# A change to a kernel

A Trainium2 kernel in Tile for eight cores. Each change is traced through the code before it is run; then its result is given, and at the end why.

## The inputs

From the reference program:

~~~python
kernel_name = 'mk_prb_d1_jaxref_r8_cf0fcd'
_drawn_inputs = setup_float32
def setup_float32(seed: int=0):
    np.random.seed(seed)
    _w = jnp.asarray
    def _L0_attn_setup():
        import jax, jax.numpy as jnp
        import numpy as np
        N_HEAD = 16
        NEG_INF = jnp.finfo(jnp.float32).min
        key = jax.random.key(0)
        k1, k2, k3, k4 = jax.random.split(key, 4)
        B, T, C = (4, 256, 128)
        x = jax.random.normal(k1, (B, T, C), dtype=jnp.float32)
        w_attn = jax.random.normal(k2, (C, 3 * C), dtype=jnp.float32) * C ** (-0.5)
        w_proj = jax.random.normal(k3, (C, C), dtype=jnp.float32) * C ** (-0.5)
        decay_raw = jax.random.normal(k4, (N_HEAD,), dtype=jnp.float32)
        return {'x': x, 'w_attn': w_attn, 'w_proj': w_proj, 'decay_raw': decay_raw}
    _L0_attn_in = _L0_attn_setup()
    def _L0_ffn_setup():
        import jax, jax.numpy as jnp
        import numpy as np
        B, T, D = (2, 256, 128)
        E, DFF, TOPK = (8, 512, 2)
        TEMPERATURE = 1.0
        key = jax.random.key(0)
        k_x, k_w1, k_w2, k_r = jax.random.split(key, 4)
        x = jax.random.normal(k_x, (B, T, D), dtype=jnp.float32)
        W1 = jax.random.normal(k_w1, (E, DFF, D), dtype=jnp.float32) * 0.02
        W2 = jax.random.normal(k_w2, (E, D, DFF), dtype=jnp.float32) * 0.02
        Wr = jax.random.normal(k_r, (E, D), dtype=jnp.float32) * 0.02
        return {'x': x, 'W1': W1, 'W2': W2, 'Wr': Wr}
    _L0_ffn_in = _L0_ffn_setup()
    _d = {'L0_attn_x': _L0_attn_in['x'], 'L0_attn_w_attn': _L0_attn_in['w_attn'], 'L0_attn_w_proj': _L0_attn_in['w_proj'], 'L0_attn_decay_raw': _L0_attn_in['decay_raw'], 'L0_ffn_W1': _L0_ffn_in['W1'], 'L0_ffn_W2': _L0_ffn_in['W2'], 'L0_ffn_Wr': _L0_ffn_in['Wr']}
    _x0 = _d['L0_attn_x']
    _d['L0_attn_x'] = jax.random.normal(jax.random.fold_in(jax.random.key(0), 1), (8, 512, 128), dtype=_x0.dtype)
    del _x0
    return _d
def setup_float32(seed=0):
    import zlib
    import numpy as np
    out = dict(_drawn_inputs(seed))
    spreads = {}
    factors = {}
    for name, (base, spread) in spreads.items():
        noise = np.random.default_rng([zlib.crc32(name.encode()), seed]).standard_normal(out[name].shape)
        drawn = base * np.exp(spread * noise) if base else spread * noise
        out[name] = jnp.asarray(drawn.astype(out[name].dtype))
    for name, factor in factors.items():
        out[name] = (out[name] * factor).astype(out[name].dtype)
    return out
def setup_inputs():
    return {k: jnp.asarray(v).astype(jnp.bfloat16) for k, v in setup_float32(0).items()}
~~~

## The kernel

This version passes the check below.

~~~python
import concourse.bass as bass
import concourse.tile as tile
from concourse import mybir
from concourse.libnrt import PhysicalAddress, get_dma_mask_from_physical, logical_to_physical_core_id
from concourse.masks import make_identity
F32 = mybir.dt.float32
BF16 = mybir.dt.bfloat16
ACT = mybir.ActivationFunctionType
ALU = mybir.AluOpType
AX = mybir.AxisListType
GROUP = [list(range(8))]
POOL, DVE, ACTE, PE = mybir.EngineType.Pool, mybir.EngineType.DVE, mybir.EngineType.Activation, mybir.EngineType.PE
CAP = 112
def input_shard_spec():
    all8 = ("core_a", "core_b", "hbm")
    return {
        "L0_attn_x": (all8, None, None),
        "L0_ffn_W1": (all8, None, None),
        "L0_ffn_W2": (all8, None, None),
        "L0_attn_decay_raw": (all8,),
    }
def kernel(tc, ins, outs):
    nc = tc.nc
    x_d, wa_d, wp_d = ins["L0_attn_x"], ins["L0_attn_w_attn"], ins["L0_attn_w_proj"]
    dec_d, w1_d, w2_d, wr_d = ins["L0_attn_decay_raw"], ins["L0_ffn_W1"], ins["L0_ffn_W2"], ins["L0_ffn_Wr"]
    out_d = outs[0]
    SCALE = float(8 ** -0.5)
    with tc.sbuf_pool(name="const", bufs=1) as cp, \
         tc.sbuf_pool(name="work", bufs=3) as wk, \
         tc.psum_pool(name="big", bufs=2) as pbig, \
         tc.psum_pool(name="acc", bufs=2) as pacc, \
         tc.psum_pool(name="yps", bufs=1) as pyp, \
         tc.tile_pool(name="dram", bufs=1, space=bass.MemoryType.DRAM) as dp, \
         tc.manual_schedule(engines={POOL, DVE, ACTE, PE}):
        nc.scalar.preload_act_table_set("natural_log_exp_and_others")
        x = cp.tile([128, 4, 128], BF16, name="x")
        nc.sync.dma_start(out=x[:], in_=x_d[0].rearrange("(p t) d -> p t d", t=4))
        dec = cp.tile([128, 2], BF16, name="dec")
        nc.scalar.dma_start(out=dec[:], in_=dec_d[:].unsqueeze(0).to_broadcast([128, 2]))
        wa = cp.tile([128, 384], BF16, name="wa")
        nc.sync.dma_start(out=wa[:], in_=wa_d[:, :])
        w1 = cp.tile([128, 4, 128], BF16, name="w1")
        nc.sync.dma_start(out=w1[:], in_=w1_d[0].rearrange("(t p) d -> p t d", p=128))
        w2 = cp.tile([128, 512], BF16, name="w2")
        nc.sync.dma_start(out=w2[:], in_=w2_d[0])
        wr = cp.tile([8, 128], BF16, name="wr")
        nc.sync.dma_start(out=wr[:], in_=wr_d[:, :])
        wp = cp.tile([128, 128], BF16, name="wp")
        nc.sync.dma_start(out=wp[:], in_=wp_d[:, :])
        dist = cp.tile([128, 512], F32, name="dist")
        nc.gpsimd.iota(dist[:], pattern=[[1, 512]], base=0, channel_multiplier=-1,
                       allow_small_or_imprecise_dtypes=True)
        ident = cp.tile([128, 128], BF16, name="ident")
        make_identity(nc, ident[:])
        hmask = cp.tile([128, 16], F32, name="hmask")
        nc.gpsimd.memset(hmask[:], 1.0)
        nc.gpsimd.affine_select(out=hmask[:], in_=hmask[:], compare_op=ALU.is_ge, fill=0.0, base=0,
                                pattern=[[-8, 16]], channel_multiplier=1)
        nc.gpsimd.affine_select(out=hmask[:], in_=hmask[:], compare_op=ALU.is_ge, fill=0.0, base=7,
                                pattern=[[8, 16]], channel_multiplier=-1)
        ones = cp.tile([128, 128], BF16, name="ones")
        nc.gpsimd.memset(ones[:], 1.0)
        tri = cp.tile([128, 128], BF16, name="tri")
        nc.gpsimd.affine_select(out=tri[:], in_=ones[:], compare_op=ALU.is_ge, fill=0.0, base=0,
                                pattern=[[1, 128]], channel_multiplier=-1)
        va = cp.tile([128, 4, 16, 9], BF16, name="va")
        nc.gpsimd.memset(va[:], 1.0)
        nc.vector.tensor_scalar(dist[:], dist[:], 0.0, None, op0=ALU.max)
        lg = cp.tile([128, 512], F32, name="lg")
        nc.scalar.activation(lg[:], dist[:], ACT.Ln, bias=1.0)
        sp = cp.tile([128, 2], F32, name="sp")
        sp2 = cp.tile([128, 2], F32, name="sp2")
        sp3 = cp.tile([128, 2], F32, name="sp3")
        dcy = cp.tile([128, 2], F32, name="dcy")
        tmine = [cp.tile([128, 512], BF16, name=f"tmine{j}") for j in range(2)]
        toep = [cp.tile([128, 8, 512], BF16, name=f"toep{j}") for j in range(2)]
        wmine = cp.tile([128, 1024], BF16, name="wmine")
        wall = cp.tile([128, 8, 1024], BF16, name="wall")
        every = cp.tile([128, 8, 512], BF16, name="every")
        st = cp.tile([128, 4, 6], F32, name="st")
        mv = cp.tile([128, 4, 2], F32, name="mv")
        for t in range(4):
            nc.vector.bn_stats(st[:, t, :], x[:, t, :])
        for t in range(4):
            nc.vector.bn_aggr(mv[:, t, :], st[:, t, :])
        ve = cp.tile([128, 4], F32, name="ve")
        nc.vector.tensor_scalar(ve[:], mv[:, :, 1], 1e-5, None, op0=ALU.add)
        nc.vector.scalar_tensor_tensor(sp[:], dec[:], -1.0, dec[:], op0=ALU.mult, op1=ALU.min)
        lnv = cp.tile([128, 4], F32, name="lnv")
        nc.scalar.activation(lnv[:], ve[:], ACT.Ln)
        rstd = cp.tile([128, 4], F32, name="rstd")
        nc.scalar.activation(rstd[:], lnv[:], ACT.Exp, scale=-0.5)
        nc.scalar.activation(sp2[:], sp[:], ACT.Exp)
        nc.scalar.activation(sp3[:], sp2[:], ACT.Ln, bias=1.0)
        xn = cp.tile([128, 4, 128], BF16, name="xn")
        for t in range(4):
            nc.vector.tensor_scalar(xn[:, t, :], x[:, t, :], mv[:, t, 0:1], rstd[:, t:t + 1],
                                    op0=ALU.subtract, op1=ALU.mult)
        nc.vector.scalar_tensor_tensor(dcy[:], dec[:], 0.0, sp3[:], op0=ALU.max, op1=ALU.add)
        def decay_table(j):
            u = wk.tile([128, 512], F32, name="u")
            nc.scalar.activation(u[:], lg[:], ACT.Ln, bias=1.0, scale=dcy[:, j:j + 1])
            nc.scalar.activation(tmine[j][:], u[:], ACT.Exp, scale=-1.0)
            nc.gpsimd.affine_select(out=tmine[j][:, 0:128], in_=tmine[j][:, 0:128],
                                    compare_op=ALU.is_ge, fill=0.0, base=0,
                                    pattern=[[1, 128]], channel_multiplier=-1)
        decay_table(0)
        pt = pacc.tile([128, 1024], BF16, name="acc")
        for f in range(4):
            nc.tensor.transpose(pt[:, f * 128:(f + 1) * 128], w1[:, f, :], ident[:])
        for f in range(4):
            nc.tensor.transpose(pt[:, 512 + f * 128:512 + (f + 1) * 128], w2[:, f * 128:(f + 1) * 128], ident[:])
        pxt = pacc.tile([128, 512], BF16, name="acc")
        for t in range(4):
            nc.tensor.transpose(pxt[:, t * 128:(t + 1) * 128], xn[:, t, :], ident[:])
        xnT = cp.tile([128, 512], BF16, name="xnT")
        nc.vector.tensor_copy(xnT[:].rearrange("d (p t) -> d t p", t=4), pxt[:].rearrange("d (t p) -> d t p", t=4))
        xnT4 = xnT[:].rearrange("d (p t) -> d t p", t=4)
        ps = pbig.tile([128, 2, 512], F32, name="big")
        nc.tensor.matmul(ps[:, 0, :], wa[:, 128:256], xnT[:], start=True, stop=True)
        nc.tensor.matmul(ps[:, 1, :], wa[:, 0:128], xnT[:], start=True, stop=True)
        kT = cp.tile([128, 512], BF16, name="kT")
        nc.vector.tensor_copy(kT[:], ps[:, 0, :])
        qT = cp.tile([128, 512], BF16, name="qT")
        nc.scalar.copy(qT[:], ps[:, 1, :])
        heads = [2 * i + j for j in range(2) for i in range(8)]
        km = {}
        def mask_k(n):
            for h in heads[n:n + 2]:
                km[h] = cp.tile([128, 512], BF16, name=f"km{h}")
                nc.vector.tensor_scalar(km[h][:], kT[:], hmask[:, h:h + 1], None, op0=ALU.mult)
        mask_k(0)
        decay_table(1)
        nc.scalar.copy(wmine[:], pt[:])
        SH = {}
        yp = [pyp.tile([128, 2, 16, 9], F32, name=f"yp{i}") for i in range(2)]
        e_of, p_of = {}, {}
        def score(q, n):
            hs = heads[4 * q:4 * q + 4]
            s = pbig.tile([128, 2, 512], F32, name="big")
            if n < 4:
                for jj in range(2):
                    h = hs[2 * (n // 2) + jj]
                    if n % 2 == 0:
                        nc.tensor.matmul(s[:, jj, :], km[h][:, 0:128], qT[:], start=True, stop=True)
                    else:
                        nc.tensor.matmul(s[:, jj, 0:384], km[h][:, 128:256], qT[:, 128:512], start=True, stop=True)
                        nc.tensor.matmul(s[:, jj, 384:512], km[h][:, 384:512], qT[:, 384:512], start=True, stop=True)
            else:
                for jj in range(4):
                    nc.tensor.matmul(s[:, jj // 2, (jj % 2) * 256:(jj % 2) * 256 + 256], km[hs[jj]][:, 256:384],
                                     qT[:, 256:512], start=True, stop=True)
            e = wk.tile([128, 2, 512], BF16, name="e", bufs=8)
            nc.scalar.activation(e[:], s[:], ACT.Exp, scale=SCALE)
            e_of[q, n] = e
        def weigh(q, n):
            tp = toep[q // 2]
            e = e_of[q, n]
            p = wk.tile([128, 2, 512], BF16, name="p", bufs=12)
            p_of[q, n] = p
            i0 = 4 * (q % 2) + 2 * (n // 2)
            if n == 4:
                i0 = 4 * (q % 2)
                nc.vector.tensor_tensor(p[:].rearrange("p a (b c) -> p (a b) c", b=2), e[:].rearrange("p a (b c) -> p (a b) c", b=2),
                                        tp[:, i0:i0 + 4, 0:256], op=ALU.mult)
            elif n % 2 == 0:
                nc.vector.tensor_tensor(p[:], e[:], tp[:, i0:i0 + 2, :], op=ALU.mult)
            else:
                nc.vector.tensor_tensor(p[:, :, 0:384], e[:, :, 0:384], tp[:, i0:i0 + 2, 0:384], op=ALU.mult)
                nc.vector.tensor_tensor(p[:, :, 384:512], e[:, :, 384:512], tp[:, i0:i0 + 2, 0:128], op=ALU.mult)
        def attend(q, i):
            h = heads[4 * q + i]
            pa, pb, pc = p_of[q, 2 * (i // 2)], p_of[q, 2 * (i // 2) + 1], p_of[q, 4]
            jj = i % 2
            for qt in range(4):
                for ki in range(qt + 1):
                    d = (qt - ki) * 128
                    if ki == 0:
                        lt = pa[:, jj, d:d + 128]
                    elif ki == 1:
                        lt = pb[:, jj, d:d + 128]
                    elif ki == 2:
                        lt = pc[:, i // 2, (i % 2) * 256 + d:(i % 2) * 256 + d + 128]
                    else:
                        lt = pb[:, jj, 384:512]
                    nc.tensor.matmul(yp[qt // 2][:, qt % 2, h, :], lt, va[:, ki, h, :], start=(ki == 0), stop=(ki == qt))
        def v_proj():
            pv = pacc.tile([128, 4, 128], F32, name="acc")
            for t in range(4):
                nc.tensor.matmul(pv[:, t, :], xnT[:, t * 128:(t + 1) * 128], wa[:, 256:384], start=True, stop=True)
            nc.vector.tensor_copy(va[:, :, :, 0:8], pv[:].rearrange("p t (h d) -> p t h d", h=16))
        iot = cp.tile([128, 8, CAP], BF16, name="iot")
        iop = cp.tile([128, 1], F32, name="iop")
        lgt = cp.tile([128, 4, 8], F32, name="lgt")
        mk = cp.tile([128, 4, 8], BF16, name="mk")
        gate = cp.tile([128, 4, 8], BF16, name="gate")
        posm = cp.tile([128, 4, 8], BF16, name="posm")
        G = [cp.tile([128, 8, CAP], BF16, name=f"G{t}") for t in range(4)]
        GT = cp.tile([128, 4, 8, 128], BF16, name="GT")
        posb = cp.tile([128, 4, 8, 128], BF16, name="posb")
        xg = [cp.tile([128, 8, CAP], BF16, name=f"xg{q}") for q in range(2)]
        gsl = cp.tile([128, 2, 8], F32, name="gsl")
        pos_d = dp.tile([32, 128], BF16, name="pos_d")
        def route_logits():
            pw = pacc.tile([128, 8], BF16, name="acc")
            nc.tensor.transpose(pw[:], wr[:], ident[0:8, 0:8])
            wrT = cp.tile([128, 8], BF16, name="wrT")
            nc.vector.tensor_copy(wrT[:], pw[:])
            plg = pacc.tile([128, 4, 8], F32, name="acc")
            for t in range(4):
                nc.tensor.matmul(plg[:, t, :], xnT4[:, t, :], wrT[:], start=True, stop=True)
            nc.vector.tensor_copy(lgt[:], plg[:])
        def route_top2():
            m8 = cp.tile([128, 4, 8], F32, name="m8")
            for t in range(4):
                nc.vector.max(m8[:, t, :], lgt[:, t, :])
            el = cp.tile([128, 4, 8], F32, name="el")
            nc.vector.tensor_tensor(mk[:], lgt[:], m8[:, :, 1:2].to_broadcast([128, 4, 8]), op=ALU.is_ge)
            nc.vector.tensor_tensor(el[:], lgt[:], m8[:, :, 0:1].to_broadcast([128, 4, 8]), op=ALU.subtract)
            SH["el"] = el
        def route_pos():
            pp = pacc.tile([128, 2, 2, 8], F32, name="acc")
            nc.tensor.matmul(pp[:].rearrange("p q t e -> p (q t e)"), tri[:], mk[:].rearrange("p t e -> p (t e)"), start=True, stop=False)
            nc.tensor.matmul(pp[:, :, 1, :], ones[:], mk[:].rearrange("p (q t) e -> p q t e", q=2)[:, :, 0, :], start=False, stop=True)
            nc.vector.tensor_tensor(posm[:], pp[:].rearrange("p q t e -> p (q t) e"), mk[:], op=ALU.mult)
            ptp = pacc.tile([32, 128], BF16, name="acc")
            nc.tensor.transpose(ptp[:], posm[:].rearrange("p t e -> p (t e)"), ident[:])
            pst = cp.tile([32, 128], BF16, name="pst")
            nc.vector.tensor_copy(pst[:], ptp[:])
            nc.sync.dma_start(out=pos_d[:], in_=pst[:])
            nc.sync.dma_start(out=posb[0:CAP].rearrange("p t e k -> p (t e k)"),
                              in_=pos_d[:].rearrange("a b -> (a b)").unsqueeze(0).to_broadcast([CAP, 4096]))
        def route_gate():
            el = SH["el"]
            ee = cp.tile([128, 4, 8], F32, name="ee")
            nc.scalar.activation(ee[:], el[:], ACT.Exp)
            nc.vector.tensor_tensor(ee[:], ee[:], mk[:], op=ALU.mult)
            gs = cp.tile([128, 4], F32, name="gs")
            nc.vector.reduce_sum(gs[:], ee[:], axis=AX.X)
            gr = cp.tile([128, 4], F32, name="gr")
            nc.vector.reciprocal(gr[:], gs[:])
            nc.vector.tensor_tensor(gate[:], ee[:], gr[:].unsqueeze(2).to_broadcast([128, 4, 8]), op=ALU.mult)
        def make_g(t):
            nc.vector.tensor_tensor(G[t][:], iot[:], posm[:, t, :].unsqueeze(2).to_broadcast([128, 8, CAP]), op=ALU.is_equal)
        def make_gt(t):
            nc.vector.tensor_scalar(GT[0:CAP, t], posb[0:CAP, t], iop[0:CAP, 0:1], None, op0=ALU.is_equal)
        def gather(q, half):
            pg = pacc.tile([128, 4, CAP], F32, name="acc")
            for k in range(2):
                t = 2 * q + k
                nc.tensor.matmul(pg[:], xn[:, t, :], G[t][:, 4 * half:4 * half + 4, :], start=(k == 0), stop=(k == 1))
            nc.vector.tensor_copy(xg[q][:, 4 * half:4 * half + 4, :], pg[:])
        def slot_gates():
            pgs = pacc.tile([CAP, 2, 8], F32, name="acc")
            for q in range(2):
                for e in range(8):
                    for k in range(2):
                        t = 2 * q + k
                        nc.tensor.matmul(pgs[:, q, e:e + 1], G[t][:, e, :], gate[:, t, e:e + 1], start=(k == 0), stop=(k == 1))
            nc.vector.tensor_copy(gsl[0:CAP], pgs[:])
        steps = [(q, n) for q in range(4) for n in range(5)]
        between = {
            0: [lambda: mask_k(2), v_proj, route_logits, route_top2],
            1: [route_pos, route_gate, lambda: weigh(0, 0)],
            2: [lambda: mask_k(4)], 3: [lambda: mask_k(6)], 6: [lambda: mask_k(8)], 8: [lambda: mask_k(10)],
            10: [lambda: gather(0, 0)], 11: [lambda: mask_k(12), lambda: gather(0, 1)], 13: [lambda: mask_k(14)],
            14: [lambda: gather(1, 0)], 15: [lambda: gather(1, 1)], 16: [lambda: make_gt(0), slot_gates],
            17: [lambda: make_gt(1)], 18: [lambda: make_gt(2)], 19: [lambda: make_gt(3)],
        }
        weighed = {0: [], 1: []}
        LAGW, todo_w = 2, []
        with tc.collective(replica_groups=GROUP, shared_outs=[toep[0][:], toep[1][:], wall[:]], sems=3) as cc:
            inc = [cc.remote_dma_broadcast_einops(toep[j][:], tmine[j][:], remote_sem=cc.sems[j], repeat="R p f -> S p R f") for j in range(2)]
            inc.append(cc.remote_dma_broadcast_einops(wall[:], wmine[:], remote_sem=cc.sems[2], repeat="R p f -> S p R f"))
            nc.gpsimd.iota(iot[:], pattern=[[0, 8], [1, CAP]], base=1, channel_multiplier=0, allow_small_or_imprecise_dtypes=True)
            nc.gpsimd.iota(iop[:], pattern=[[0, 1]], base=1, channel_multiplier=1, allow_small_or_imprecise_dtypes=True)
            nc.gpsimd.memset(every[:], 0.0)
            cc.wait_inc(cc.sems[0], inc[0], acquire=[toep[0][:]])
            done = set([(0, 0)])
            for i, (q, n) in enumerate(steps):
                score(q, n)
                for f in between.get(i, []):
                    f()
                if i == 1:
                    make_g(0)
                    make_g(1)
                    cc.wait_inc(cc.sems[1], inc[1], acquire=[toep[1][:]])
                    make_g(2)
                    make_g(3)
                    cc.wait_inc(cc.sems[2], inc[2], acquire=[wall[:]])
                if i >= 1:
                    a = steps[i - 1]
                    if a not in done:
                        weigh(*a)
                        done.add(a)
                if i >= 6 and (i - 6) % 5 < 4:
                    attend((i - 6) // 5, (i - 6) % 5)
            weigh(3, 4)
        units = [(q, i) for q in range(2) for i in range(4)]
        h_of, y_of = {}, {}
        def up(u):
            q, i = units[u]
            ph = pbig.tile([128, 2, 512], F32, name="big")
            for k in range(2):
                e = 2 * i + k
                for f in range(4):
                    nc.tensor.matmul(ph[:, k, f * CAP:(f + 1) * CAP], wall[:, e, f * 128:(f + 1) * 128], xg[q][:, e, :], start=True, stop=True)
            ht = wk.tile([128, 2, 4 * CAP], BF16, name="ht")
            nc.scalar.activation(ht[:], ph[:, :, 0:4 * CAP], ACT.Silu)
            h_of[u] = ht
        def down(u):
            q, i = units[u]
            py = pacc.tile([128, 2, 128], F32, name="acc")
            for k in range(2):
                e = 2 * i + k
                for f in range(4):
                    nc.tensor.matmul(py[0:CAP, k, :], h_of[u][:, k, f * CAP:(f + 1) * CAP],
                                     wall[:, e, 512 + f * 128:512 + (f + 1) * 128], start=(f == 0), stop=(f == 3))
            ys = wk.tile([128, 2, 128], BF16, name="ys")
            nc.vector.tensor_tensor(ys[0:CAP], py[0:CAP], gsl[0:CAP, q, 2 * i:2 * i + 2].unsqueeze(2).to_broadcast([CAP, 2, 128]), op=ALU.mult)
            y_of[u] = ys
        up(0)
        for i in range(4):
            attend(3, i)
        up(1)
        yn = cp.tile([128, 4, 16, 8], BF16, name="yn")
        rl = cp.tile([128, 4, 16], F32, name="rl")
        for i in range(2):
            nc.vector.reciprocal(rl[:, 2 * i:2 * i + 2, :], yp[i][:, :, :, 8])
            for k in range(2):
                t = 2 * i + k
                nc.vector.tensor_tensor(yn[:, t], yp[i][:, k, :, 0:8], rl[:, t, :].unsqueeze(2).to_broadcast([128, 16, 8]), op=ALU.mult)
        down(0)
        pyt = pacc.tile([128, 512], BF16, name="acc")
        for t in range(4):
            nc.tensor.transpose(pyt[:, t * 128:(t + 1) * 128], yn[:, t].rearrange("p h d -> p (h d)"), ident[:])
        ynT = cp.tile([128, 512], BF16, name="ynT")
        nc.vector.tensor_copy(ynT[:], pyt[:])
        pf = pyp.tile([128, 4, 128], F32, name="yp0")
        nc.tensor.matmul(pf[:].rearrange("p t d -> p (t d)"), ident[:], x[:].rearrange("p t d -> p (t d)"), start=True, stop=False, skip_group_check=True)
        up(2)
        down(1)
        for t in range(4):
            nc.tensor.matmul(pf[:, t, :], ynT[:].rearrange("c (p t) -> c t p", t=4)[:, t, :], wp[:], start=False, stop=False, skip_group_check=True)
        def combine(u):
            q, i = units[u]
            for k in range(2):
                e = 2 * i + k
                for t in (2 * q, 2 * q + 1):
                    nc.tensor.matmul(pf[:, t, :], GT[0:CAP, t, e, :], y_of[u][0:CAP, k, :], start=False, stop=(e == 7), skip_group_check=True)
        combine(0)
        for u in range(2, 8):
            if u + 1 < 8:
                up(u + 1)
            down(u)
            combine(u - 1)
        combine(7)
        omine = cp.tile([128, 4, 128], BF16, name="omine")
        nc.vector.tensor_copy(omine[:], pf[:])
        with tc.collective(replica_groups=GROUP, shared_outs=[every[:]], sems=1) as cc:
            for arm in tc.SwitchCoreId([mybir.EngineType.Pool]):
                rank = arm.logical % 8
                base = arm.logical - rank
                phys = [logical_to_physical_core_id(base % 128 + r, arm.node_id_4 & 1, trn_type="TRN2") for r in range(8)]
                masks = [get_dma_mask_from_physical(phys[r], phys[0]) for r in range(8)]
                if rank:
                    to = PhysicalAddress.from_phys(phys[0])
                    cc.remote_dma(every[:, rank, :], omine[:].rearrange("p t d -> p (t d)"), remote_sem=cc.sems[0],
                                  pid=to.pnc, routing_id=to.rid, dma_engine_mask=masks[rank])
                else:
                    cc.wait_entry_barrier(synchronizes=[every[:]])
                    cc.wait_inc(cc.sems[0], sum(bin(m).count("1") for m in masks[1:]), acquire=[every[:, 1:, :]])
        nc.scalar.dma_start(out=out_d[0].rearrange("(p t) d -> p (t d)", t=4), in_=omine[:].rearrange("p t d -> p (t d)"))
        nc.sync.dma_start(out=out_d[1:8].rearrange("b (p t) d -> p b (t d)", t=4), in_=every[:, 1:, :])
~~~

## The check

Each version is built for the chip and then run in the instruction-level simulator with its race detector on. The run must end, and the outputs must be finite and agree with the reference within bounds. A version can fail by a data race, a semaphore race, a deadlock, NaN or inf, wrong values, a read of memory that it has not written, or a refusal by the build. The simulator fills memory that was never written with NaN and refuses most reads of bytes that still belong to an earlier tile. Tile gives a tile its slot at its first write; tiles of one tag take their slots in the order in which the code first writes them, while other ready work may be reordered; a deadlock over slots is found when the kernel is built.

## Change 1, to the kernel above

~~~diff
--- before.py
+++ after.py
@@ -1,3 +1,4 @@
+from contextlib import ExitStack
 import concourse.bass as bass
 import concourse.tile as tile
 from concourse import mybir
@@ -47,6 +48,13 @@
         nc.sync.dma_start(out=wr[:], in_=wr_d[:, :])
         wp = cp.tile([128, 128], BF16, name="wp")
         nc.sync.dma_start(out=wp[:], in_=wp_d[:, :])
+        zero = cp.tile([128, 512], BF16, name="zero")
+        nc.gpsimd.memset(zero[:], 0.0)
+        pz = pyp.tile([128, 512], F32, name="yp0")
+        def warm(n):
+            for _ in range(n):
+                nc.tensor.matmul(pz[:], zero[:, 0:128], zero[:], start=True, stop=True)
+        warm(8)
         dist = cp.tile([128, 512], F32, name="dist")
         nc.gpsimd.iota(dist[:], pattern=[[1, 512]], base=0, channel_multiplier=-1,
                        allow_small_or_imprecise_dtypes=True)
@@ -65,6 +73,10 @@
                                 pattern=[[1, 128]], channel_multiplier=-1)
         va = cp.tile([128, 4, 16, 9], BF16, name="va")
         nc.gpsimd.memset(va[:], 1.0)
+        iot = cp.tile([128, 8, CAP], BF16, name="iot")
+        nc.gpsimd.iota(iot[:], pattern=[[0, 8], [1, CAP]], base=1, channel_multiplier=0, allow_small_or_imprecise_dtypes=True)
+        iop = cp.tile([128, 1], F32, name="iop")
+        nc.gpsimd.iota(iop[:], pattern=[[0, 1]], base=1, channel_multiplier=1, allow_small_or_imprecise_dtypes=True)
         nc.vector.tensor_scalar(dist[:], dist[:], 0.0, None, op0=ALU.max)
         lg = cp.tile([128, 512], F32, name="lg")
         nc.scalar.activation(lg[:], dist[:], ACT.Ln, bias=1.0)
@@ -79,20 +91,22 @@
         every = cp.tile([128, 8, 512], BF16, name="every")
         st = cp.tile([128, 4, 6], F32, name="st")
         mv = cp.tile([128, 4, 2], F32, name="mv")
-        for t in range(4):
-            nc.vector.bn_stats(st[:, t, :], x[:, t, :])
-        for t in range(4):
-            nc.vector.bn_aggr(mv[:, t, :], st[:, t, :])
         ve = cp.tile([128, 4], F32, name="ve")
-        nc.vector.tensor_scalar(ve[:], mv[:, :, 1], 1e-5, None, op0=ALU.add)
+        lnv = cp.tile([128, 4], F32, name="lnv")
+        rstd = cp.tile([128, 4], F32, name="rstd")
+        xn = cp.tile([128, 4, 128], BF16, name="xn")
+        for i in range(2):
+            for t in (2 * i, 2 * i + 1):
+                nc.vector.bn_stats(st[:, t, :], x[:, t, :])
+            for t in (2 * i, 2 * i + 1):
+                nc.vector.bn_aggr(mv[:, t, :], st[:, t, :])
+            hs = slice(2 * i, 2 * i + 2)
+            nc.vector.tensor_scalar(ve[:, hs], mv[:, hs, 1], 1e-5, None, op0=ALU.add)
+            nc.scalar.activation(lnv[:, hs], ve[:, hs], ACT.Ln)
+            nc.scalar.activation(rstd[:, hs], lnv[:, hs], ACT.Exp, scale=-0.5)
         nc.vector.scalar_tensor_tensor(sp[:], dec[:], -1.0, dec[:], op0=ALU.mult, op1=ALU.min)
-        lnv = cp.tile([128, 4], F32, name="lnv")
-        nc.scalar.activation(lnv[:], ve[:], ACT.Ln)
-        rstd = cp.tile([128, 4], F32, name="rstd")
-        nc.scalar.activation(rstd[:], lnv[:], ACT.Exp, scale=-0.5)
         nc.scalar.activation(sp2[:], sp[:], ACT.Exp)
         nc.scalar.activation(sp3[:], sp2[:], ACT.Ln, bias=1.0)
-        xn = cp.tile([128, 4, 128], BF16, name="xn")
         for t in range(4):
             nc.vector.tensor_scalar(xn[:, t, :], x[:, t, :], mv[:, t, 0:1], rstd[:, t:t + 1],
                                     op0=ALU.subtract, op1=ALU.mult)
@@ -104,34 +118,56 @@
             nc.gpsimd.affine_select(out=tmine[j][:, 0:128], in_=tmine[j][:, 0:128],
                                     compare_op=ALU.is_ge, fill=0.0, base=0,
                                     pattern=[[1, 128]], channel_multiplier=-1)
+        comm = ExitStack()
+        cc = comm.enter_context(tc.collective(replica_groups=GROUP, shared_outs=[toep[0][:], toep[1][:], wall[:]], sems=3))
+        inc = []
+        def share(dst, src):
+            inc.append(cc.remote_dma_broadcast_einops(dst[:], src[:], remote_sem=cc.sems[len(inc)], repeat="R p f -> S p R f"))
         decay_table(0)
+        share(toep[0], tmine[0])
+        decay_table(1)
+        share(toep[1], tmine[1])
         pt = pacc.tile([128, 1024], BF16, name="acc")
         for f in range(4):
             nc.tensor.transpose(pt[:, f * 128:(f + 1) * 128], w1[:, f, :], ident[:])
         for f in range(4):
             nc.tensor.transpose(pt[:, 512 + f * 128:512 + (f + 1) * 128], w2[:, f * 128:(f + 1) * 128], ident[:])
+        wrT = cp.tile([128, 8], BF16, name="wrT")
+        pw = pbig.tile([128, 8], BF16, name="big")
+        nc.tensor.transpose(pw[:], wr[:], ident[0:8, 0:8])
+        nc.scalar.copy(wrT[:], pw[:])
+        warm(3)
         pxt = pacc.tile([128, 512], BF16, name="acc")
         for t in range(4):
             nc.tensor.transpose(pxt[:, t * 128:(t + 1) * 128], xn[:, t, :], ident[:])
         xnT = cp.tile([128, 512], BF16, name="xnT")
         nc.vector.tensor_copy(xnT[:].rearrange("d (p t) -> d t p", t=4), pxt[:].rearrange("d (t p) -> d t p", t=4))
         xnT4 = xnT[:].rearrange("d (p t) -> d t p", t=4)
-        ps = pbig.tile([128, 2, 512], F32, name="big")
-        nc.tensor.matmul(ps[:, 0, :], wa[:, 128:256], xnT[:], start=True, stop=True)
-        nc.tensor.matmul(ps[:, 1, :], wa[:, 0:128], xnT[:], start=True, stop=True)
+        warm(2)
+        psk = pbig.tile([128, 512], F32, name="big")
+        psq = pbig.tile([128, 512], F32, name="big")
+        nc.tensor.matmul(psk[:], wa[:, 128:256], xnT[:], start=True, stop=True)
+        nc.tensor.matmul(psq[:], wa[:, 0:128], xnT[:], start=True, stop=True)
         kT = cp.tile([128, 512], BF16, name="kT")
-        nc.vector.tensor_copy(kT[:], ps[:, 0, :])
+        nc.vector.tensor_copy(kT[:], psk[:])
         qT = cp.tile([128, 512], BF16, name="qT")
-        nc.scalar.copy(qT[:], ps[:, 1, :])
+        nc.scalar.copy(qT[:], psq[:])
+        lgt = cp.tile([128, 4, 8], F32, name="lgt")
+        plg = pacc.tile([128, 4, 8], F32, name="acc")
+        for t in range(4):
+            nc.tensor.matmul(plg[:, t, :], xnT4[:, t, :], wrT[:], start=True, stop=True)
+        nc.scalar.copy(lgt[:], plg[:])
+        nc.scalar.copy(wmine[:], pt[:])
+        share(wall, wmine)
+        nc.gpsimd.memset(every[:], 0.0)
+        warm(2)
         heads = [2 * i + j for j in range(2) for i in range(8)]
         km = {}
-        def mask_k(n):
-            for h in heads[n:n + 2]:
+        def mask_k(n, m=1):
+            for h in heads[n:n + m]:
                 km[h] = cp.tile([128, 512], BF16, name=f"km{h}")
                 nc.vector.tensor_scalar(km[h][:], kT[:], hmask[:, h:h + 1], None, op0=ALU.mult)
-        mask_k(0)
-        decay_table(1)
-        nc.scalar.copy(wmine[:], pt[:])
+        mask_k(0, 2)
         SH = {}
         yp = [pyp.tile([128, 2, 16, 9], F32, name=f"yp{i}") for i in range(2)]
         e_of, p_of = {}, {}
@@ -150,10 +186,11 @@
                 for jj in range(4):
                     nc.tensor.matmul(s[:, jj // 2, (jj % 2) * 256:(jj % 2) * 256 + 256], km[hs[jj]][:, 256:384],
                                      qT[:, 256:512], start=True, stop=True)
-            e = wk.tile([128, 2, 512], BF16, name="e", bufs=8)
+            e = wk.tile([128, 2, 512], BF16, name="e", bufs=12)
             nc.scalar.activation(e[:], s[:], ACT.Exp, scale=SCALE)
             e_of[q, n] = e
-        def weigh(q, n):
+        def weigh(q, n, eng=None):
+            eng = eng or (nc.gpsimd if (q, n) in on_pool else nc.vector)
             tp = toep[q // 2]
             e = e_of[q, n]
             p = wk.tile([128, 2, 512], BF16, name="p", bufs=12)
@@ -161,13 +198,13 @@
             i0 = 4 * (q % 2) + 2 * (n // 2)
             if n == 4:
                 i0 = 4 * (q % 2)
-                nc.vector.tensor_tensor(p[:].rearrange("p a (b c) -> p (a b) c", b=2), e[:].rearrange("p a (b c) -> p (a b) c", b=2),
+                eng.tensor_tensor(p[:].rearrange("p a (b c) -> p (a b) c", b=2), e[:].rearrange("p a (b c) -> p (a b) c", b=2),
                                         tp[:, i0:i0 + 4, 0:256], op=ALU.mult)
             elif n % 2 == 0:
-                nc.vector.tensor_tensor(p[:], e[:], tp[:, i0:i0 + 2, :], op=ALU.mult)
+                eng.tensor_tensor(p[:], e[:], tp[:, i0:i0 + 2, :], op=ALU.mult)
             else:
-                nc.vector.tensor_tensor(p[:, :, 0:384], e[:, :, 0:384], tp[:, i0:i0 + 2, 0:384], op=ALU.mult)
-                nc.vector.tensor_tensor(p[:, :, 384:512], e[:, :, 384:512], tp[:, i0:i0 + 2, 0:128], op=ALU.mult)
+                eng.tensor_tensor(p[:, :, 0:384], e[:, :, 0:384], tp[:, i0:i0 + 2, 0:384], op=ALU.mult)
+                eng.tensor_tensor(p[:, :, 384:512], e[:, :, 384:512], tp[:, i0:i0 + 2, 0:128], op=ALU.mult)
         def attend(q, i):
             h = heads[4 * q + i]
             pa, pb, pc = p_of[q, 2 * (i // 2)], p_of[q, 2 * (i // 2) + 1], p_of[q, 4]
@@ -189,9 +226,6 @@
             for t in range(4):
                 nc.tensor.matmul(pv[:, t, :], xnT[:, t * 128:(t + 1) * 128], wa[:, 256:384], start=True, stop=True)
             nc.vector.tensor_copy(va[:, :, :, 0:8], pv[:].rearrange("p t (h d) -> p t h d", h=16))
-        iot = cp.tile([128, 8, CAP], BF16, name="iot")
-        iop = cp.tile([128, 1], F32, name="iop")
-        lgt = cp.tile([128, 4, 8], F32, name="lgt")
         mk = cp.tile([128, 4, 8], BF16, name="mk")
         gate = cp.tile([128, 4, 8], BF16, name="gate")
         posm = cp.tile([128, 4, 8], BF16, name="posm")
@@ -201,15 +235,6 @@
         xg = [cp.tile([128, 8, CAP], BF16, name=f"xg{q}") for q in range(2)]
         gsl = cp.tile([128, 2, 8], F32, name="gsl")
         pos_d = dp.tile([32, 128], BF16, name="pos_d")
-        def route_logits():
-            pw = pacc.tile([128, 8], BF16, name="acc")
-            nc.tensor.transpose(pw[:], wr[:], ident[0:8, 0:8])
-            wrT = cp.tile([128, 8], BF16, name="wrT")
-            nc.vector.tensor_copy(wrT[:], pw[:])
-            plg = pacc.tile([128, 4, 8], F32, name="acc")
-            for t in range(4):
-                nc.tensor.matmul(plg[:, t, :], xnT4[:, t, :], wrT[:], start=True, stop=True)
-            nc.vector.tensor_copy(lgt[:], plg[:])
         def route_top2():
             m8 = cp.tile([128, 4, 8], F32, name="m8")
             for t in range(4):
@@ -240,8 +265,11 @@
             gr = cp.tile([128, 4], F32, name="gr")
             nc.vector.reciprocal(gr[:], gs[:])
             nc.vector.tensor_tensor(gate[:], ee[:], gr[:].unsqueeze(2).to_broadcast([128, 4, 8]), op=ALU.mult)
+        pose = [cp.tile([128, 8, CAP], BF16, name=f"pose{t}") for t in range(4)]
+        def spread(t):
+            nc.gpsimd.tensor_copy(pose[t][:], posm[:, t, :].unsqueeze(2).to_broadcast([128, 8, CAP]))
         def make_g(t):
-            nc.vector.tensor_tensor(G[t][:], iot[:], posm[:, t, :].unsqueeze(2).to_broadcast([128, 8, CAP]), op=ALU.is_equal)
+            nc.vector.tensor_tensor(G[t][:], iot[:], pose[t][:], op=ALU.is_equal)
         def make_gt(t):
             nc.vector.tensor_scalar(GT[0:CAP, t], posb[0:CAP, t], iop[0:CAP, 0:1], None, op0=ALU.is_equal)
         def gather(q, half):
@@ -259,43 +287,39 @@
                         nc.tensor.matmul(pgs[:, q, e:e + 1], G[t][:, e, :], gate[:, t, e:e + 1], start=(k == 0), stop=(k == 1))
             nc.vector.tensor_copy(gsl[0:CAP], pgs[:])
         steps = [(q, n) for q in range(4) for n in range(5)]
-        between = {
-            0: [lambda: mask_k(2), v_proj, route_logits, route_top2],
-            1: [route_pos, route_gate, lambda: weigh(0, 0)],
-            2: [lambda: mask_k(4)], 3: [lambda: mask_k(6)], 6: [lambda: mask_k(8)], 8: [lambda: mask_k(10)],
-            10: [lambda: gather(0, 0)], 11: [lambda: mask_k(12), lambda: gather(0, 1)], 13: [lambda: mask_k(14)],
-            14: [lambda: gather(1, 0)], 15: [lambda: gather(1, 1)], 16: [lambda: make_gt(0), slot_gates],
-            17: [lambda: make_gt(1)], 18: [lambda: make_gt(2)], 19: [lambda: make_gt(3)],
+        on_pool = {(1, 0), (1, 2), (2, 0), (2, 2), (3, 0)}
+        M = lambda n: (lambda: mask_k(n))
+        W = lambda q, n: (lambda: weigh(q, n))
+        plan = {
+            0: [M(2), M(3), v_proj, route_top2, M(4), route_pos, M(5), M(6)],
+            1: [M(7), route_gate, W(0, 0), lambda: [spread(t) for t in range(4)]],
+            2: [W(0, 1)],
+            3: [W(0, 2), lambda: make_g(0)],
+            4: [W(0, 3), lambda: make_g(1), M(8)],
+            5: [W(0, 4), M(9), lambda: make_g(2)],
+            6: [W(1, 0), lambda: cc.wait_inc(cc.sems[1], inc[1], acquire=[toep[1][:]]), M(10), lambda: make_g(3)],
+            7: [W(1, 1), M(11)],
+            8: [W(1, 2), M(12)],
+            9: [W(1, 3), M(13)],
+            10: [W(1, 4), M(14), lambda: gather(0, 0)],
+            11: [W(2, 0), M(15), lambda: gather(0, 1)],
+            12: [W(2, 1)],
+            13: [W(2, 2), lambda: cc.wait_inc(cc.sems[2], inc[2], acquire=[wall[:]])],
+            14: [W(2, 3), lambda: gather(1, 0)],
+            15: [W(2, 4), lambda: gather(1, 1)],
+            16: [W(3, 0)],
+            17: [W(3, 1), slot_gates],
+            18: [W(3, 2)],
+            19: [W(3, 3), W(3, 4)],
         }
-        weighed = {0: [], 1: []}
-        LAGW, todo_w = 2, []
-        with tc.collective(replica_groups=GROUP, shared_outs=[toep[0][:], toep[1][:], wall[:]], sems=3) as cc:
-            inc = [cc.remote_dma_broadcast_einops(toep[j][:], tmine[j][:], remote_sem=cc.sems[j], repeat="R p f -> S p R f") for j in range(2)]
-            inc.append(cc.remote_dma_broadcast_einops(wall[:], wmine[:], remote_sem=cc.sems[2], repeat="R p f -> S p R f"))
-            nc.gpsimd.iota(iot[:], pattern=[[0, 8], [1, CAP]], base=1, channel_multiplier=0, allow_small_or_imprecise_dtypes=True)
-            nc.gpsimd.iota(iop[:], pattern=[[0, 1]], base=1, channel_multiplier=1, allow_small_or_imprecise_dtypes=True)
-            nc.gpsimd.memset(every[:], 0.0)
-            cc.wait_inc(cc.sems[0], inc[0], acquire=[toep[0][:]])
-            done = set([(0, 0)])
-            for i, (q, n) in enumerate(steps):
-                score(q, n)
-                for f in between.get(i, []):
-                    f()
-                if i == 1:
-                    make_g(0)
-                    make_g(1)
-                    cc.wait_inc(cc.sems[1], inc[1], acquire=[toep[1][:]])
-                    make_g(2)
-                    make_g(3)
-                    cc.wait_inc(cc.sems[2], inc[2], acquire=[wall[:]])
-                if i >= 1:
-                    a = steps[i - 1]
-                    if a not in done:
-                        weigh(*a)
-                        done.add(a)
-                if i >= 6 and (i - 6) % 5 < 4:
-                    attend((i - 6) // 5, (i - 6) % 5)
-            weigh(3, 4)
+        cc.wait_inc(cc.sems[0], inc[0], acquire=[toep[0][:]])
+        for i, (q, n) in enumerate(steps):
+            score(q, n)
+            for f in plan.get(i, []):
+                f()
+            if i >= 7 and (i - 7) % 5 < 4:
+                attend((i - 7) // 5, (i - 7) % 5)
+        comm.close()
         units = [(q, i) for q in range(2) for i in range(4)]
         h_of, y_of = {}, {}
         def up(u):
@@ -323,6 +347,8 @@
         for i in range(4):
             attend(3, i)
         up(1)
+        for t in range(2):
+            make_gt(t)
         yn = cp.tile([128, 4, 16, 8], BF16, name="yn")
         rl = cp.tile([128, 4, 16], F32, name="rl")
         for i in range(2):
@@ -349,6 +375,8 @@
                 for t in (2 * q, 2 * q + 1):
                     nc.tensor.matmul(pf[:, t, :], GT[0:CAP, t, e, :], y_of[u][0:CAP, k, :], start=False, stop=(e == 7), skip_group_check=True)
         combine(0)
+        for t in range(2, 4):
+            make_gt(t)
         for u in range(2, 8):
             if u + 1 < 8:
                 up(u + 1)
~~~

### Trace

1. The diff in order.
- `ExitStack` import.
- New `zero` tile; `pz` in PSUM tag `yp0`; `warm(n)` matmuls.
- `iot`, `iop` moved earlier on Pool.
- Norm statistics split into two halves of `ve`, `lnv`, `rstd`.
- The collective is opened through `comm`, with `share` for three sends on `sems[0..2]`; both decay tables run early.
- `pw` in tag `big`; `wrT` and `lgt` by ACT; `ps` split into `psk`, `psq`; `wmine` copy moved after the `lgt` copy; `every` memset moved.
- `mask_k(n, m=1)`; `e` gets 12 buffers; `weigh` may run on Pool.
- `pose` and `spread`; `make_g` reads `pose`.
- `between` becomes `plan`; the attend lag becomes 7; `comm.close()`.
- `make_gt` calls moved to the tail.

2. PSUM. Tag `big` has 2 slots of 2 banks, `acc` 2 of 1 bank, `yp0` and `yp1` one bank each: 4 + 2 + 2 = 8 banks. `pz` is 512 F32 = 2048 bytes, exactly one bank, so the total stays 8. Its last writer is the `warm(2)` before `mask_k(0, 2)`. `yp[0]` is first written in `attend`, later in the code and on the same engine, so the slot can pass on. `pz` is never read.

3. Does `acc` lock up? `pt` takes one slot, `pxt` the other. `plg` is written while `pt` is unread, since `nc.scalar.copy(wmine[:], pt[:])` follows the `lgt` copy on ACT. The slot of `pxt` is free once DVE has made `xnT`, which `plg` needs anyway. Slots come from a free pool, so `plg` takes that one and `pt` need not go first. The wait closes.

4. Tag `big`: `pw`, `psk`, then `psq` waits for `pw`, released by the ACT copy to `wrT`, which is before `qT` on ACT. Score 0 then takes the slot of whichever of `psk`, `psq` is released. No cycle.

5. Sends. `share(toep[0], tmine[0])` follows `decay_table(0)`, which writes all 512 columns and its affine select; `inc` then has length 1, so the next use is `sems[1]`, then `sems[2]` for `wall`. Waits use the matching indices: before the loop, at step 6, at step 13. W(2,0) at step 11 comes after the acquire of `toep[1]`; `up(0)` comes after the acquire of `wall`. The three sends precede the three waits in the code, so no core withholds one of these sends behind one of these waits.

6. Pool operands. `weigh` on Pool multiplies `e` and `toep` into `p`, all SBUF; `spread` reads `posm`, SBUF. The Trainium skill's PSUM page bars Pool only from PSUM, so the place of these operands is legal. `pose` is written at step 1; `make_g(0)` reads it at step 3 and `make_g(3)` at step 6, ahead of `gather(0, 0)` at 10 and `gather(1, 0)` at 14.

7. Masks. `mask_k(0, 2)` gives positions 0 and 1. Step 0 adds 2 to 6, step 1 adds 7. Score (0,2) at step 2 needs 2 and 3; score (1,0) at step 5 needs 4 and 5. Positions 8 to 11 arrive at steps 4 to 7 for step 10; 12 to 15 at steps 8, 9, 10, 11, with M(12) at 8, M(13) at 9, M(14) at 10, M(15) at 11, for step 15. All names exist before use.

8. Weights. W(0,0) runs at step 1, W(1,0) at 6, W(2,2) at 13, W(3,3) and W(3,4) at 19; each follows its score. Slots of `p`: the 13th tile, (2,2), reuses (0,0), last read by `attend(0, 1)` at step 8. The 20th, (3,4), reuses (1,2), last read by `attend(1, 3)` at step 15. Both are released before they are wanted. `e` with 12 slots is looser still.

9. Attends. The line is `if i >= 7 and (i - 7) % 5 < 4:` with `attend((i - 7) // 5, (i - 7) % 5)`, for i up to 19.
- i = 7: (0,0). i = 10: (0,3). i = 11: remainder 4, none.
- i = 12 to 15: (1,0) to (1,3). i = 16: none.
- i = 17: (2,0). i = 18: (2,1). i = 19: 12 // 5 = 2, remainder 2, so (2,2).

`attend(2, 3)` would fall at i = 20, and `steps` holds 20 entries, 0 to 19. Under the old lag of 6, i = 19 gave 13, that is (2,3). Is the missing call made elsewhere? After `comm.close()` the tail has `up(0)`, then `for i in range(4): attend(3, i)`, which covers only q = 3. No other call appears. So 15 of 16 heads are attended.

10. Which bytes stay unwritten? `h = heads[4 * q + i]` with q = 2, i = 3 is `heads[11]`. The list is 0, 2, …, 14, then 1, 3, 5, 7, so it is head 7. Each attend matmul writes only `yp[qt // 2][:, qt % 2, h, :]`, nine F32 values. No matmul writes head 7 in either `yp` tile, and a start flag clears bits and not data, as the Trainium skill's PSUM page states.

11. Who reads them? `nc.vector.reciprocal(rl[:, 0:2, :], yp[0][:, :, :, 8])` in the first trip takes all 16 heads, head 7 included; the product with `yp[i][:, k, :, 0:8]` follows. In `yp[0]` those bytes were last written by `pz`, an earlier tile in the same slot; offsets 63 to 71 and 207 to 215 in F32 lie inside its 512 columns. In `yp[1]` the bank has had no earlier tile, so its head 7 was never written. The first read is therefore of another tile's bytes, the second of unwritten memory.

12. Remaining places. `make_gt(0)` and `make_gt(1)` precede `combine(0)`; 2 and 3 precede `combine(4)`, the first to use them. `every` is zeroed well before the second collective. SBUF grows by 1 KiB for `zero`, 7 KiB for `pose` and 8 KiB for `e`; a rough total stays below 190 KiB against about 208 usable. The halved statistics cover t = 0 to 3 before `xn` reads them. These close.

13. Weighing. Semaphores, slots and Pool operands show no fault. The dropped `attend(2, 3)` is certain on every schedule and on all cores, and is met at the reciprocal over `yp[0]`, before any output could carry NaN or a wrong number. The forecast is a failure on a read of bytes that this tile never received.

Verdict before the run: it reads memory that it has not written, or goes out of bounds (chance of passing: 2 in 100).

### Result

The version read memory that it had not written, or went out of bounds.

~~~text
concourse.bass_interp.WorkerFailure: Worker process crashed during simulation: 1 (exit code 1), 2 (exit code 1), 4 (exit code 1), 5 (exit code 1), 6 (exit code 1), 7 (exit code 1), 8 (exit code 1)
Worker 1 raised RuntimeError: Attempt to read data for psum tensor yp0_264 (id: 8) accessed memory that's potentially conflicting with
- yp0_130 (line 53, id: 1)
(The other workers' errors are in this exception's `raised`, and on stderr.)
~~~

## Trying a fix

Steps 9 to 11 found this fault: `yp0_264` is `yp[0]`, and `yp0_130` (line 53) is `pz`, whose bytes the reciprocal meets at head 7. A repair must supply `attend(2, 3)`; issuing it after the loop keeps the new lag of 7.

~~~diff
--- before.py
+++ after.py
@@ -320,4 +320,5 @@
             if i >= 7 and (i - 7) % 5 < 4:
                 attend((i - 7) // 5, (i - 7) % 5)
+        attend(2, 3)
         comm.close()
         units = [(q, i) for q in range(2) for i in range(4)]
~~~

The call completes the 16 heads, so both `yp` tiles are written in full before the two reciprocals. Its operands, `p` of (2, 2), (2, 3) and (2, 4), are weighed by step 15, and the last tile of `p` takes the slot of (1, 2), so they are still held. No tile or bank is added. The plan's masks, weights, gathers and gates recount in full. What remains is a fault in the tail or the second collective that the early stop hid. Chance of passing: 90 in 100.

The patched version passed the check.

The run bears out the dropped call: with it the version passes, though it was not run on a chip. The message does not name the reciprocal as the reader; that is inferred from the code. The patch cures the fault and gives up nothing of the change. The call could also stand in the tail, ahead of the loop over `attend(3, i)`.

## Why change 1 failed

The rule is the one given in the check: most reads of bytes still belonging to an earlier tile are refused, as this one was. Before the change, the lag of 6 protected these lines: at i = 19, 19 - 6 = 13 gave `attend(2, 3)`, the last call that the tail does not make.

A chip would be harmed too: the PSUM page says a start flag clears bits and not data, so head 7 would be built from leftovers in the bank.

The trace in hindsight. Step 9 decided it, by running the attend indices to i = 19 and finding no other call for (2,3); steps 10 and 11 carried it to the bytes and their earlier owner. The patched version keeps the sends, waits, Pool operands and mask order closed in steps 5 to 8, and passes. Unsettled by any run: the `yp[1]` half of step 11, since the simulator stopped at `yp0`.

To carry over. When the lag between producer and consumer in a fixed-length loop grows, run the consumer's indices to the last trip and check that each dropped call is made elsewhere, before any read of what it should have written.
